# A change to a kernel

A Trainium2 kernel in raw Bass. Each change is traced through the code before it is run; then its result is given, and at the end why.

## The inputs

From the reference program:

~~~python
kernel_name = 'mk_seq_postln_d1_jaxref_r4_43dfb8'
~~~

The reference program's inputs, by name, type and shape:

~~~text
L0_attn_x: float32 [8, 1024, 256]
L0_attn_Wq: float32 [256, 1024]
L0_attn_bq: float32 [1024]
L0_attn_Wk: float32 [256, 1024]
L0_attn_bk: float32 [1024]
L0_attn_Wv: float32 [256, 1024]
L0_attn_bv: float32 [1024]
L0_attn_Wo: float32 [1024, 256]
L0_attn_bo: float32 [256]
L0_ffn_in_proj_w: float32 [768, 256]
L0_ffn_in_proj_b: float32 [768]
L0_ffn_out_proj_w: float32 [256, 256]
L0_ffn_out_proj_b: float32 [256]
L0_ffn_ln1_g: float32 [256]
L0_ffn_ln1_b: float32 [256]
L0_ffn_ln2_g: float32 [256]
L0_ffn_ln2_b: float32 [256]
L0_ffn_wg: float32 [256, 8]
L0_ffn_w1: float32 [8, 256, 1024]
L0_ffn_b1: float32 [8, 1024]
L0_ffn_w2: float32 [8, 1024, 256]
L0_ffn_b2: float32 [8, 256]
~~~

## The kernel

This version passes the check below. Parts that the changes do not touch are left out, as marked.

~~~python
from contextlib import ExitStack
import concourse.bass as bass
from concourse import mybir
F32 = mybir.dt.float32
BF16 = mybir.dt.bfloat16
ALU = mybir.AluOpType
ACT = mybir.ActivationFunctionType
AX = mybir.AxisListType
P = 128
B, S, D = 8, 1024, 256
NB = P // B
T = S // NB
CH = D // P
H, C = 16, 64
HID = H * C
HH = H // 2
HC = HH * C
MH = 4
E, FF = 8, 1024
FC = FF // P
CAP = B * S // E
EPS = 1e-5
NEG = -1e30
SPLIT = 52
ROWS = C - SPLIT
GROUPS = [(0, 4), (44, 8)] + [g for j in range(4, 24, 4) for g in ((j, 4), (44 - j, 4))]
NG = len(GROUPS)
SLOTS, VSLOTS = 4, 4
RB = 4
NRB = ROWS // RB
assert NG % SLOTS == 0 and NG % VSLOTS == 0 and ROWS == NG and sum(nj for _, nj in GROUPS) == SPLIT
FT = 4
def size(g):
    j0, nj = GROUPS[g]
    return nj * HH * (SPLIT - j0)
def slot_size(i, slots):
    return max(size(g) for g in range(i, NG, slots))
def build(nc, x, Wq, bq, Wk, bk, Wv, bv, Wo, bo, in_w, in_b, out_w, out_b, g1, be1, g2, be2, wg, w1, b1, w2, b2, out):
    with ExitStack() as ctx:
        def sb(name, shape, dt=F32):
            return ctx.enter_context(nc.sbuf_tensor("sb_" + name, shape, dt))
        def ps(name):
            return ctx.enter_context(nc.psum_tensor("ps_" + name, [P, 512], F32))
        def sems(names):
            return [ctx.enter_context(nc.semaphore(n)) for n in names.split()]
        wqkv = sb("wqkv", [P, CH, 3, HID])
# ... lines 47 to 51 left out
        BO = 3 * HID
        BV, BOUT, BE = BO + D, BO + 2 * D, BO + 3 * D
        NBIAS = BE + E * D
# ... lines 55 to 63 left out
        before = sb("before", [P, P], BF16)
        gains = sb("gains", [P, 4, D])
        scan_max = sb("scan_max", [P, HC])
        scan_min = sb("scan_min", [P, HC])
        first_of = sb("first_of", [P, E])
        NJ = max(nj for _, nj in GROUPS)
        causal = sb("causal", [P, NJ, NJ])
        minus_half = sb("minus_half", [P, FT])
        minus_later = sb("minus_later", [3, 2])
        x_in = sb("x_in", [P, D])
        xT = sb("xT", [P, CH, P])
# ... lines 75 to 80 left out
        ARENA = sum(slot_size(i, SLOTS) for i in range(SLOTS)) + sum(slot_size(i, VSLOTS) for i in range(VSLOTS))
        arena = sb("arena", [P, max(ARENA, 5 * 2048)])
# ... lines 83 to 107 left out
        var = sb("var", [P, 1])
        rstd = sb("rstd", [P, 1])
        chosen = sb("chosen", [P, T, E], BF16)
        keep = sb("keep", [P, T])
        keep4 = [sb(f"keep4_{i}", [P, FT]) for i in range(2)]
        st4 = sb("st4", [P, FT, 6])
        mv4 = sb("mv4", [P, FT, 2])
        var4 = sb("var4", [P, FT])
        rstd4 = sb("rstd4", [P, FT])
        prob, pv, at = [], [], 0
        for i in range(SLOTS):
            prob.append(arena[:, at:at + slot_size(i, SLOTS)])
# ... lines 120 to 130 left out
        bqk_raw = wide[3][0:4, 0:P]
        b2_raw = wide[4][0:3, :]
        bias_raw = prow[:].rearrange("p r h c -> p (r h c)")[0:3, 0:NBIAS]
        last = [wqkv[:, i, :, :].rearrange("p a n -> p (a n)").rearrange("p (f c d) -> p f c d", f=FT, c=3)
                for i in range(2)]
        q_ps = [ps("q0"), ps("q1")]
        v_ps = [ps("v0"), ps("v1")]
        acc_d, acc_n = ps("acc_d"), ps("acc_n")
        post, pre = ps("post"), ps("pre")
        scratch = nc.dram_tensor("scratch", [T, P, 3, D], F32, kind="Internal").ap()
# ... lines 141 to 157 left out
            "pv2_ps rden2_done o2_done o2T_ps o2T_sb out_ps y1_norm y1_gain y1_done y1_stored y1T_ps y1T_sb "
            "gate_ps lmax_done shifted_done lsum_done first_done fmax_done chosen_done gate_done "
            "moe_ps z_added z_stored")
        (rank_ps, rank_seq, keep_done, tiles_loaded0, tiles_loaded1, fin_seq, fin_var, fin_rstd, fin_out,
         out_stored0, out_stored1) = sems(
            "rank_ps rank_seq keep_done tiles_loaded0 tiles_loaded1 fin_seq fin_var fin_rstd fin_out "
            "out_stored0 out_stored1")
        loaded_e = [loaded_e0, loaded_e1]
        tiles_loaded = [tiles_loaded0, tiles_loaded1]
        out_stored = [out_stored0, out_stored1]
        xt = x.rearrange("l (t n) d -> t l n d", n=NB)
        outt = out.rearrange("l (t n) d -> t l n d", n=NB)
        def tile_of(ap, i):
            if isinstance(i, int):
                return ap[i]
            sub = ap[bass.ds(i, 1)]
            return sub.rearrange("a p c d -> (a p) c d")
        def by_head(ap, w=C):
            return ap.rearrange("p (h c) -> p h c", c=w)
        def group(buf, g):
            j0, nj = GROUPS[g]
            return buf[:, 0:size(g)].rearrange("p (j h i) -> p j h i", j=nj, h=HH)
        def row(ap):
            return ap.rearrange("(a n) -> a n", a=1)
        PLAN = {
# ... lines 183 to 187 left out
            "dve": [{3: ["fin"], 5: ["r"], 6: ["x2"], 7: ["pre_k"], 8: ["pre_q", "qk"], 9: ["pre_m"], 10: ["sc"]},
                    {0: ["pT"], 1: ["pv2"], 3: ["fin", "r2"], 4: ["y1"], 6: ["gate", "pre_k"], 7: ["pre_q", "gate_"],
                     8: ["pre_m", "moe0"], 10: ["moe1"]}],
            "pool": [{5: ["r"]}, {3: ["r2"]}],
        }
        def stages(eng, half, k, old, post_tile, next_half):
            for name in PLAN[eng][half].get(k, []):
                if next_half if name.startswith("pre") else old if name in ("fin", "at") else post_tile:
                    yield name
        def all_periods(eng, period):
            period(0, 0, new=True, old=False, post_tile=False, next_half=True)
            period(0, 1, new=True, old=True, post_tile=False, next_half=True)
            with eng.Fori(1, T - 1) as t:
                period(t, 0, new=True, old=True, post_tile=True, next_half=True)
                period(t, 1, new=True, old=True, post_tile=True, next_half=True)
            period(T - 1, 0, new=True, old=True, post_tile=True, next_half=True)
            period(T - 1, 1, new=True, old=True, post_tile=True, next_half=False)
            period(T, 0, new=False, old=True, post_tile=True, next_half=False)
            period(T, 1, new=False, old=False, post_tile=True, next_half=False)
        def behind(t, half, k, lag):
            if k >= lag:
                return t, half, k - lag
            return (t, 0, k - lag + NG) if half else (t - 1, 1, k - lag + NG)
        def halves(t, half):
            return t * 2 + half
        def nth(t, half, g):
            return t * (2 * NG) + (half * NG + g + 1)
        def wait(eng, sem, value):
            if not isinstance(value, int) or value > 0:
                eng.wait_ge(sem, value)
        block = ctx.enter_context(nc.Block())
        @block.sync
        def _(sp):
            for i, w in enumerate((Wq, Wk, Wv)):
                sp.dma_start(wqkv[:, :, i, :], w.rearrange("(c p) n -> p c n", p=P)).then_inc(loaded_w, 16)
            sp.dma_start(x_in[:], xt[0]).then_inc(x_loaded, 16)
            sp.dma_start(in_w_raw, in_w.rearrange("(r p) d -> p r d", p=P)).then_inc(loaded_raw, 16)
# ... lines 225 to 239 left out
            with sp.Fori(1, E // 2) as pair:
                for i in range(2):
                    e = pair * 2 + i
                    sp.wait_ge(we_ps, pair * 2 + (i - 1))
                    sp.dma_start(w1s[i], tile_of(w1.rearrange("e (c p) f -> e p c f", p=P), e)).then_inc(loaded_e[i], 16)
                    sp.dma_start(w2s[i], tile_of(w2.rearrange("e (c p) d -> e p c d", p=P), e)).then_inc(loaded_e[i], 16)
            def period(t, half, new, old, post_tile, next_half):
                if half == 0 and new and next_half and not (isinstance(t, int) and t == T - 1):
                    sp.wait_ge(xT_ps, t + 1)
                    sp.dma_start(x_in[:], tile_of(xt, t + 1)).then_inc(x_loaded, 16)
                if not post_tile:
                    return
                if half == 0:
                    wait(sp, r_done, t * 2 - 2)
                    sp.dma_start(x_res[:], tile_of(xt, t - 1)).then_inc(res_loaded, 16)
                    sp.wait_ge(x2_done, t)
                    sp.dma_start(tile_of(scratch, t - 1)[:, 0, :], x2[:]).then_inc(x2_stored, 16)
                else:
                    sp.wait_ge(y1_done, t)
                    sp.dma_start(tile_of(scratch, t - 1)[:, 1, :], y1[:]).then_inc(y1_stored, 16)
                    sp.wait_ge(z_added, t * 8)
                    sp.dma_start(tile_of(scratch, t - 1)[:, 2, :], z[:]).then_inc(z_stored, 16)
            all_periods(sp, period)
            sp.wait_ge(x2_stored, 16 * T)
            sp.wait_ge(y1_stored, 16 * T)
            sp.wait_ge(z_stored, 16 * T)
            sp.wait_ge(rank_ps, 3)
            def load(i, b):
                sp.dma_start(last[i].rearrange("p f c d -> p f (c d)"),
                             scratch[bass.ds(b * FT, FT)].rearrange("t p c d -> p t (c d)")).then_inc(tiles_loaded[i], 16)
            def store(i, b):
                sp.wait_ge(fin_out, b + 1)
                for f in range(FT):
                    sp.dma_start(tile_of(outt, b * FT + f), last[i][:, f, 0, :]).then_inc(out_stored[i], 16)
            load(0, 0)
            load(1, 1)
            with sp.Fori(0, T // FT // 2 - 1) as pair:
                for i in range(2):
                    store(i, pair * 2 + i)
                    sp.wait_ge(out_stored[i], pair * (16 * FT) + 16 * FT)
                    load(i, pair * 2 + (i + 2))
            for i in range(2):
                store(i, T // FT - 2 + i)
            for i in range(2):
                sp.wait_ge(out_stored[i], 16 * FT * (T // FT // 2))
        @block.gpsimd
        def _(pool):
            done = [0]
            def link(ins):
                ins.then_inc(pool_seq, 1)
                done[0] += 1
                pool.wait_ge(pool_seq, done[0])
            link(nc.gpsimd.memset(ident[:], 1.0))
            link(nc.gpsimd.affine_select(out=ident[:], in_=ident[:], compare_op=ALU.is_equal, fill=0.0, base=0,
                                         pattern=[[-1, P]], channel_multiplier=1))
            link(nc.gpsimd.memset(same_n[:], NEG))
            for l in range(-(B - 1), B):
                link(nc.gpsimd.affine_select(out=same_n[:], in_=same_n[:], compare_op=ALU.not_equal, fill=0.0,
                                             base=l * NB, pattern=[[-1, P]], channel_multiplier=1))
            blocks = [m[:].rearrange("p (l n) -> p l n", n=NB) for m in (entry, before)]
            link(nc.gpsimd.memset(entry[:], 1.0))
            link(nc.gpsimd.affine_select(out=blocks[0], in_=blocks[0], compare_op=ALU.is_ge, fill=0.0, base=0,
                                         pattern=[[-NB, B], [0, NB]], channel_multiplier=1))
            link(nc.gpsimd.affine_select(out=blocks[0], in_=blocks[0], compare_op=ALU.is_ge, fill=0.0, base=NB - 1,
                                         pattern=[[NB, B], [0, NB]], channel_multiplier=-1))
            link(nc.gpsimd.affine_select(out=earlier[:], in_=entry[:], compare_op=ALU.is_ge, fill=0.0, base=-1,
                                         pattern=[[1, P]], channel_multiplier=-1))
            link(nc.gpsimd.memset(before[:], 1.0))
            link(nc.gpsimd.affine_select(out=blocks[1], in_=blocks[1], compare_op=ALU.is_ge, fill=0.0, base=-1,
                                         pattern=[[NB, B], [0, NB]], channel_multiplier=-1))
            link(nc.gpsimd.memset(minus_later[:], -1.0))
            for part in range(2):
                link(nc.gpsimd.affine_select(out=minus_later[:, part:part + 1], in_=minus_later[:, part:part + 1],
                                             compare_op=ALU.is_ge, fill=0.0, base=-1 - part, pattern=[[0, 1]],
                                             channel_multiplier=1))
            link(nc.gpsimd.memset(minus_half[:], -0.5))
            link(nc.gpsimd.memset(causal[:], 0.0))
            link(nc.gpsimd.affine_select(out=causal[:], in_=causal[:], compare_op=ALU.is_ge, fill=NEG, base=0,
                                         pattern=[[-1, NJ], [1, NJ]], channel_multiplier=0))
            nc.gpsimd.memset(ones3[:], 1.0).then_inc(consts_ready, 1)
            pool.wait_ge(bias_ready, 2)
            nc.gpsimd.memset(prow[:], 0.0).then_inc(rows_zero, 1)
            def period(t, half, new, old, post_tile, next_half):
                for k in range(NG):
                    if new:
                        n, (j0, nj) = nth(t, half, k), GROUPS[k]
                        p = group(prob[k % SLOTS], k)
                        if k == 0:
                            pool.wait_ge(m_ready, halves(t, half) + 1)
                        pool.wait_ge(b_done, n)
                        nc.gpsimd.tensor_tensor(
                            p, p, by_head(negm[half][:])[:, :, j0:SPLIT].unsqueeze(1).broadcast_to([P, nj, HH, SPLIT - j0]),
                            ALU.add).then_inc(a_added, 1)
                        pool.wait_ge(a_added, n)
                        corner = p[:, :, :, 0:nj]
                        nc.gpsimd.tensor_tensor(corner, corner, causal[:, 0:nj, 0:nj].unsqueeze(2).broadcast_to([P, nj, HH, nj]),
                                                ALU.add).then_inc(a_done, 1)
                    for name in stages("pool", half, k, old, post_tile, next_half):
                        if name in ("r", "r2"):
                            pool.wait_ge(var_ready, t * 2 - (1 if name == "r" else 0))
                            nc.gpsimd.tensor_tensor(rstd[:], var[:], minus_half[:, 0:1], ALU.pow).then_inc(rstd_ready, 1)
            all_periods(pool, period)
            with pool.Fori(0, T // FT) as b:
                for i in range(2):
                    pool.wait_ge(fin_var, b * 2 + (i + 1))
                    nc.gpsimd.tensor_tensor(rstd4[:], var4[:], minus_half[:], ALU.pow).then_inc(fin_rstd, 1)
        @block.tensor
        def _(pe):
            mm = nc.tensor.matmul
# ... lines 349 to 384 left out
            def bias(bank, at, n):
                mm(bank[:, 0:n], ones3[:], bias3[:, at:at + n], start=True, stop=False)
            def project(bank, half, which):
                bias(bank, which * HID + half * HC, HC)
                for c in range(CH):
                    ins = mm(bank[:], xT[:, c, :], wqkv[:, c, which, half * HC:(half + 1) * HC], start=False, stop=(c == CH - 1))
                return ins
            def prepare(name, t, half):
                tn, hn = (t, 1) if half == 0 else (t + 1, 0)
                n = halves(tn, hn)
                if name == "pre_x":
                    pe.wait_ge(x_loaded, tn * 16 + 16)
                    wait(pe, k_sb, n)
                    for c in range(CH):
                        ins = nc.tensor.transpose(pre[:, c * P:(c + 1) * P], x_in[:, c * P:(c + 1) * P], ident[:])
                    ins.then_inc(xT_ps, 1)
                if name == "pre_k":
                    if hn == 0:
                        pe.wait_ge(xT_sb, tn + 1)
                    else:
                        wait(pe, z_added, t * 8 - 8)
                        wait(pe, k_sb, n)
                    project(pre, hn, 1).then_inc(k_ps, 1)
                if name == "pre_q":
                    wait(pe, qrow_ready, n - 1)
                    wait(pe, b_done, nth(t, half, 0) - 1)
                    wait(pe, m_ready, n - 1)
                    project(q_ps[hn], hn, 0).then_inc(q_ready, 1)
                if name == "pre_v":
                    wait(pe, e_done, nth(t, half, 0) - 1)
                    wait(pe, rowe_done, n * NRB - NRB)
                    project(v_ps[hn], hn, 2).then_inc(v_ready, 1)
            def sums(t, half, g, acc, buf, ready, done):
                pe.wait_ge(ready, nth(t, half, g))
                nj, j0 = GROUPS[g][1], GROUPS[g][0]
                for j in range(nj):
                    ins = mm(by_head(acc[:])[:, :, j0:SPLIT], ident[:], group(buf, g)[:, j], start=(g == 0 and j == 0),
                             stop=(g == NG - 1 and j == nj - 1), skip_group_check=True)
                ins.then_inc(done, 1)
            def denominators(t, half, g):
                if g == 0:
                    wait(pe, recip_done, halves(t, half))
                sums(t, half, g, acc_d, prob[g % SLOTS], p_done, d_done)
            def numerators(t, half, g):
                if g == 0:
                    wait(pe, finish_done, halves(t, half))
                sums(t, half, g, acc_n, pv[g % VSLOTS], e_done, f_done)
            def transposes(bank, src, n, done):
                for c in range(n):
                    ins = nc.tensor.transpose(bank[:, c * P:(c + 1) * P], src(c), ident[:])
                ins.then_inc(done, 1)
# ... lines 436 to 519 left out
                prepare(name, -1, 1)
            def period(t, half, new, old, post_tile, next_half):
                for k in range(NG):
                    if new if k >= 3 else old:
                        denominators(*behind(t, half, k, 3))
                    for name in stages("pe", half, k, old, post_tile, next_half):
                        prepare(name, t, half)
                        work(name, t, half)
                    if new if k >= 4 else old:
                        numerators(*behind(t, half, k, 4))
            all_periods(pe, period)
            pe.wait_ge(chosen_done, T)
            pe.wait_ge(m_ready, 2 * T)
            pe.wait_ge(e_done, 2 * T * NG)
            for m, bank in zip((earlier, entry, before), (q_ps[0], q_ps[1], v_ps[0])):
                mm(bank[:], m[:], chosen[:].rearrange("p t e -> p (t e)"), start=True, stop=True).then_inc(rank_ps, 1)
        @block.scalar
        def _(act):
# ... lines 538 to 562 left out
            def copy_out(ps_sem, n, dst, src, done):
                act.wait_ge(ps_sem, n)
                nc.scalar.copy(dst, src).then_inc(done, 1)
            def prepare(name, t, half):
                tn, hn = (t, 1) if half == 0 else (t + 1, 0)
                n = halves(tn, hn)
                if name == "pre_x":
                    copy_out(xT_ps, tn + 1, xT[:].rearrange("p c n -> p (c n)"), pre[:, 0:D], xT_sb)
                if name == "pre_k":
                    act.wait_ge(k_ps, n + 1)
                    wait(act, b_done, nth(t, half, 0) - 1)
                    wait(act, kscan, n * 2 - 2)
                    nc.scalar.mul(k8[hn][:], pre[:], 0.125).then_inc(k_sb, 1)
            def work(name, t):
                if name == "exp2":
                    act.wait_ge(max_done, t)
                    for h in range(MH):
                        ins = go(sc[:, h, :], sc[:, h, :], ACT.Exp, bias=nmx[:, h:h + 1], accum_out=den2[:, h:h + 1])
                    ins.then_inc(exp2_done, 1)
                if name == "x2":
                    copy_out(x2T_ps, t, x2T[:].rearrange("p c n -> p (c n)"), post[:, 0:D], x2T_sb)
                if name == "v2":
                    copy_out(v2_ps, t, v2[:], post[:, 0:D], v2_sb)
                if name == "pT":
                    copy_out(pT_ps, t, pT[:].rearrange("p h n -> p (h n)"), post[:], pT_sb)
                if name == "o2T":
                    copy_out(o2T_ps, t, o2T[:].rearrange("p c n -> p (c n)"), post[:, 0:D], o2T_sb)
                if name == "y1T":
                    copy_out(y1T_ps, t, y1T[:].rearrange("p c n -> p (c n)"), post[:, 0:D], y1T_sb)
                if name == "gate":
                    act.wait_ge(shifted_done, t)
                    go(expd[:], shifted[:], ACT.Exp, accum_out=lsum[:]).then_inc(lsum_done, 1)
            prepare("pre_x", -1, 1)
            prepare("pre_k", -1, 1)
            act.wait_ge(rows_zero, 1)
            def period(t, half, new, old, post_tile, next_half):
                for k in range(NG):
                    if new if k >= 1 else old:
                        te, he, g = behind(t, half, k, 1)
                        act.wait_ge(a_done, nth(te, he, g))
                        p = prob[g % SLOTS]
                        go(p, p, ACT.Exp).then_inc(p_done, 1) if size(g) == p.shape[1] else \
                            go(p[:, 0:size(g)], p[:, 0:size(g)], ACT.Exp).then_inc(p_done, 1)
                    if new:
                        n, i = halves(t, half), SPLIT + k
                        if k == 0:
                            act.wait_ge(k_sb, n + 1)
                            act.wait_ge(qrow_ready, n + 1)
                            act.wait_ge(m_ready, n + 1)
                            wait(act, finish_done, n - 1)
                        if k % RB == 0:
                            wait(act, rowf_done, n * NRB - NRB + (k // RB + 1))
                        for h in range(HH):
                            ins = go(prow[:, k, h, 0:i + 1], k8[half][:, h * C:h * C + i + 1], ACT.Exp,
                                     bias=negm[half][:, h * C + i:h * C + i + 1], scale=qrow[half][:, h, k:k + 1],
                                     accum_out=drow[half][:, h, k:k + 1])
                        ins.then_inc(row_done, 1)
                    for name in stages("act", half, k, old, post_tile, next_half):
                        if name == "at":
                            c0 = 4 * (1 - half)
                            if half == 1:
                                wait(act, wo_ps, t)
                            copy_out(at_ps, halves(t, half), attnT[:, c0:c0 + 4, :].rearrange("p c n -> p (c n)"), post[:], at_sb)
                        prepare(name, t, half)
                        work(name, t)
            all_periods(act, period)
        @block.vector
        def _(dve):
            tt, stt, ts = nc.vector.tensor_tensor, nc.vector.scalar_tensor_tensor, nc.vector.tensor_scalar
            done = [0]
            def link(ins):
                ins.then_inc(dve_seq, 1)
                done[0] += 1
                dve.wait_ge(dve_seq, done[0])
# ... lines 637 to 666 left out
            def prepare(name, t, half):
                tn, hn = (t, 1) if half == 0 else (t + 1, 0)
                n = halves(tn, hn)
                if name == "pre_k":
                    dve.wait_ge(k_sb, n + 1)
                    nc.vector.tensor_tensor_scan(kmax[:], scan_max[:], k8[hn][:], 0.0, ALU.add, ALU.max).then_inc(kscan, 1)
                    nc.vector.tensor_tensor_scan(kmin[:], scan_min[:], k8[hn][:], 0.0, ALU.add, ALU.min).then_inc(kscan, 1)
                if name == "pre_q":
                    dve.wait_ge(q_ready, n + 1)
                    wait(dve, row_done, n * ROWS - ROWS)
                    nc.vector.tensor_copy(qrow[hn][:], by_head(q_ps[hn][:])[:, :, SPLIT:C]).then_inc(qrow_ready, 1)
                    dve.wait_ge(kscan, n * 2 + 2)
                    for buf in (kmax, kmin):
                        stt(out=buf[:], in0=q_ps[hn][:], scalar=-1.0, in1=buf[:], op0=ALU.mult, op1=ALU.mult).then_inc(mprod, 1)
                if name == "pre_m":
                    dve.wait_ge(mprod, n * 2 + 2)
                    wait(dve, a_added, nth(t, half, 0) - 1)
                    tt(negm[hn][:], kmax[:], kmin[:], ALU.min).then_inc(m_ready, 1)
# ... lines 685 to 696 left out
            def times_v(t, half, g):
                (j0, nj), n = GROUPS[g], nth(t, half, g)
                w = SPLIT - j0
                if g == 0:
                    dve.wait_ge(v_ready, halves(t, half) + 1)
                dve.wait_ge(p_done, n)
                wait(dve, f_done, n - VSLOTS)
                tt(group(pv[g % VSLOTS], g), group(prob[g % SLOTS], g),
                   by_head(v_ps[half][:])[:, :, j0:j0 + nj].rearrange("p h j -> p j h").unsqueeze(3).broadcast_to([P, nj, HH, w]),
                   ALU.mult).then_inc(e_done, 1)
            def rows_times_v(t, half, b):
                dve.wait_ge(v_ready, halves(t, half) + 1)
                dve.wait_ge(row_done, halves(t, half) * ROWS + (b + 1) * RB)
                p = prow[:, b * RB:(b + 1) * RB]
                tt(p, p, by_head(v_ps[half][:]).unsqueeze(1).broadcast_to([P, RB, HH, C]), ALU.mult).then_inc(rowe_done, 1)
            def rows_sum(t, half, b):
                dve.wait_ge(rowe_done, halves(t, half) * NRB + (b + 1))
                nc.vector.tensor_reduce(nrow[:, :, b * RB:(b + 1) * RB].rearrange("p h r -> p r h"),
                                        prow[:, b * RB:(b + 1) * RB], AX.X, ALU.add).then_inc(rowf_done, 1)
# ... lines 716 to 722 left out
            def finish(t, half):
                n = halves(t, half)
                dve.wait_ge(recip_done, n)
                dve.wait_ge(f_done, n * NG)
                dve.wait_ge(rowf_done, n * NRB)
                wait(dve, at_ps, n - 1)
                tt(attn[:, :, 0:SPLIT], by_head(acc_n[:])[:, :, 0:SPLIT], rden[:, :, 0:SPLIT], ALU.mult)
                tt(attn[:, :, SPLIT:C], nrow[:], rden[:, :, SPLIT:C], ALU.mult).then_inc(finish_done, 1)
# ... lines 731 to 811 left out
            prepare("pre_k", -1, 1)
            prepare("pre_q", -1, 1)
            prepare("pre_m", -1, 1)
            def period(t, half, new, old, post_tile, next_half):
                for k in range(NG):
                    if new:
                        product(t, half, k)
                    if k == 1 and old:
                        rows_times_v(*behind(t, half, 0, 1)[:2], NRB - 1)
                    if k in (5, 9) and new:
                        rows_times_v(t, half, (k - 5) // 4)
                    if new if k >= 3 else old:
                        times_v(*behind(t, half, k, 3))
                    if k == 2 and old:
                        reciprocals(t, half)
                    if k == 2 and old:
                        rows_sum(*behind(t, half, 0, 1)[:2], NRB - 1)
                    if k in (6, 10) and new:
                        rows_sum(t, half, (k - 6) // 4)
                    for name in stages("dve", half, k, old, post_tile, next_half):
                        if name == "fin":
                            finish(t, half)
                        prepare(name, t, half)
                        work(name, t)
            all_periods(dve, period)
            done[0] = 0
            def rlink(ins):
                ins.then_inc(rank_seq, 1)
                done[0] += 1
                dve.wait_ge(rank_seq, done[0])
            def by_expert(ap):
                return ap.rearrange("p (t e) -> p e t", e=E)
            restart, count, total, rank = k8[0], kmax, kmin, k8[1]
# ... lines 845 to 852 left out
            rlink(tt(by_head(rank[:], T), by_head(rank[:], T), first[:].unsqueeze(2).broadcast_to([P, E, T]), ALU.add))
            rlink(stt(out=by_head(total[:], T), in0=by_head(rank[:], T), scalar=float(CAP),
                      in1=by_expert(chosen[:].rearrange("p t e -> p (t e)")), op0=ALU.is_lt, op1=ALU.mult))
            nc.vector.tensor_reduce(keep[:], total[:].rearrange("p (e t) -> p t e", e=E), AX.X, ALU.add).then_inc(keep_done, 1)
            dve.wait_ge(keep_done, 1)
            PER = 10
            with dve.Fori(0, T // FT // 2) as pair:
                for i in range(2):
                    b = pair * 2 + i
                    buf = last[i]
                    X, Y, Z = (buf[:, :, c, :] for c in range(3))
                    seq = [0]
                    def flink(ins):
                        ins.then_inc(fin_seq, 1)
                        seq[0] += 1
                        dve.wait_ge(fin_seq, b * PER + seq[0])
                    def stats(nth_time):
                        for f in range(FT):
                            ins = nc.vector.bn_stats(st4[:, f, :], Z[:, f, :])
                        flink(ins)
                        nc.vector.memset(var4[:], EPS)
                        for f in range(FT):
                            ins = nc.vector.bn_aggr(mv4[:, f, :], st4[:, f, :])
                        flink(ins)
                        tt(var4[:], mv4[:, :, 1], var4[:], ALU.add).then_inc(fin_var, 1)
                        dve.wait_ge(fin_rstd, b * 2 + nth_time)
                    dve.wait_ge(tiles_loaded[i], pair * 16 + 16)
                    flink(nc.vector.tensor_copy(keep4[i][:], keep[:, bass.ds(b * FT, FT)]))
                    for f in range(FT):
                        ins = stt(out=Z[:, f, :], in0=Z[:, f, :], scalar=keep4[i][:, f:f + 1], in1=Y[:, f, :],
                                  op0=ALU.mult, op1=ALU.add)
                    flink(ins)
                    stats(1)
                    for f in range(FT):
                        ins = ts(Z[:, f, :], Z[:, f, :], mv4[:, f, 0:1], rstd4[:, f:f + 1], ALU.subtract, ALU.mult)
                    flink(ins)
                    flink(tt(Z, Z, gains[:, 2, :].unsqueeze(1).broadcast_to([P, FT, D]), ALU.mult))
                    flink(tt(Z, Z, gains[:, 3, :].unsqueeze(1).broadcast_to([P, FT, D]), ALU.add))
                    flink(tt(Z, Z, X, ALU.add))
                    stats(2)
                    for f in range(FT):
                        ins = ts(X[:, f, :], Z[:, f, :], mv4[:, f, 0:1], rstd4[:, f:f + 1], ALU.subtract, ALU.mult)
                    ins.then_inc(fin_out, 1)
_INS = ["L0_attn_x", "L0_attn_Wq", "L0_attn_bq", "L0_attn_Wk", "L0_attn_bk", "L0_attn_Wv", "L0_attn_bv", "L0_attn_Wo",
        "L0_attn_bo", "L0_ffn_in_proj_w", "L0_ffn_in_proj_b", "L0_ffn_out_proj_w", "L0_ffn_out_proj_b", "L0_ffn_ln1_g",
        "L0_ffn_ln1_b", "L0_ffn_ln2_g", "L0_ffn_ln2_b", "L0_ffn_wg", "L0_ffn_w1", "L0_ffn_b1", "L0_ffn_w2", "L0_ffn_b2"]
def kernel(**inputs):
# ... lines 900 to 905 left out
    for name in _INS:
        a = _np.ascontiguousarray(inputs[name])
        arrays[f"in_{name}_dram"] = a
        args.append(nc.dram_tensor(f"in_{name}_dram", a.shape, _mybir.dt.from_np(a.dtype), kind="ExternalInput").ap())
    args.append(nc.dram_tensor("out_0_dram", (B, S, D), _mybir.dt.float32, kind="ExternalOutput").ap())
# ... lines 911 to 914 left out
~~~

## The check

Each version is built for the chip and then run in the instruction-level simulator with its race detector on. The run must end, and the outputs must be finite and agree with the reference within bounds. A version can fail by a data race, a semaphore race, a deadlock, NaN or inf, wrong values, a read of memory that it has not written, or a refusal by the build. The simulator fills memory that was never written with NaN and refuses most reads of bytes that still belong to an earlier tile. The race detector takes semaphore waits and drains, with what follows from them, as order. Queue order serves between TensorE's matmuls and transposes, except in the row-tile case below; on another engine it does not order a compute instruction's write after an earlier compute instruction's read, whatever the distance. It also counts as data races, when nothing orders them, two engines on one PSUM bank and 32-partition quadrant, reads included; two matmuls from different row tiles of one tiling mode into one bank and quadrant; and two Pool instructions in which different Q7 cores both read or both write the same 16 partitions, the cores being counted from each operand's start partition. A wait on an engine's compute instruction covers its earlier compute instructions. Most reads of SBUF or PSUM bytes last written under another tensor's name are refused, padding included.

## Change 1, to the kernel above

~~~diff
--- before.py
+++ after.py
@@ -29,7 +29,8 @@
 RB = 4
 NRB = ROWS // RB
 assert NG % SLOTS == 0 and NG % VSLOTS == 0 and ROWS == NG and sum(nj for _, nj in GROUPS) == SPLIT
-FT = 4
+FT = 2
+NBAT, NBUF = T // FT, 8
 def size(g):
     j0, nj = GROUPS[g]
     return nj * HH * (SPLIT - j0)
@@ -68,7 +69,7 @@
         first_of = sb("first_of", [P, E])
         NJ = max(nj for _, nj in GROUPS)
         causal = sb("causal", [P, NJ, NJ])
-        minus_half = sb("minus_half", [P, FT])
+        minus_half = sb("minus_half", [P, 2 * FT])
         minus_later = sb("minus_later", [3, 2])
         x_in = sb("x_in", [P, D])
         xT = sb("xT", [P, CH, P])
@@ -108,12 +109,13 @@
         var = sb("var", [P, 1])
         rstd = sb("rstd", [P, 1])
         chosen = sb("chosen", [P, T, E], BF16)
-        keep = sb("keep", [P, T])
-        keep4 = [sb(f"keep4_{i}", [P, FT]) for i in range(2)]
-        st4 = sb("st4", [P, FT, 6])
-        mv4 = sb("mv4", [P, FT, 2])
-        var4 = sb("var4", [P, FT])
-        rstd4 = sb("rstd4", [P, FT])
+        keep = sb("keep", [P, T + FT])
+        keep_b = [sb(f"keep_b_{i}", [P, FT]) for i in range(2)]
+        stats = sb("stats", [P, 2, FT, 6])
+        mean_var = [sb(f"mean_var_{i}", [P, 2, FT, 2]) for i in range(2)]
+        varf = [sb(f"varf_{i}", [P, 2, FT]) for i in range(2)]
+        rstdf = [sb(f"rstdf_{i}", [P, 2, FT]) for i in range(2)]
+        shiftf = [sb(f"shiftf_{i}", [P, 2, FT]) for i in range(2)]
         prob, pv, at = [], [], 0
         for i in range(SLOTS):
             prob.append(arena[:, at:at + slot_size(i, SLOTS)])
@@ -131,8 +133,10 @@
         bqk_raw = wide[3][0:4, 0:P]
         b2_raw = wide[4][0:3, :]
         bias_raw = prow[:].rearrange("p r h c -> p (r h c)")[0:3, 0:NBIAS]
-        last = [wqkv[:, i, :, :].rearrange("p a n -> p (a n)").rearrange("p (f c d) -> p f c d", f=FT, c=3)
-                for i in range(2)]
+        def batches(ap):
+            return [ap[:, i * FT * 3 * D:(i + 1) * FT * 3 * D].rearrange("p (f c d) -> p f c d", f=FT, c=3)
+                    for i in range(NBUF // 2)]
+        last = batches(wqkv[:].rearrange("p c w n -> p (c w n)")) + batches(arena)
         q_ps = [ps("q0"), ps("q1")]
         v_ps = [ps("v0"), ps("v1")]
         acc_d, acc_n = ps("acc_d"), ps("acc_n")
@@ -158,13 +162,11 @@
             "pv2_ps rden2_done o2_done o2T_ps o2T_sb out_ps y1_norm y1_gain y1_done y1_stored y1T_ps y1T_sb "
             "gate_ps lmax_done shifted_done lsum_done first_done fmax_done chosen_done gate_done "
             "moe_ps z_added z_stored")
-        (rank_ps, rank_seq, keep_done, tiles_loaded0, tiles_loaded1, fin_seq, fin_var, fin_rstd, fin_out,
-         out_stored0, out_stored1) = sems(
-            "rank_ps rank_seq keep_done tiles_loaded0 tiles_loaded1 fin_seq fin_var fin_rstd fin_out "
-            "out_stored0 out_stored1")
+        (rank_ps, rank_seq, keep_done, fin_seq, fin_var, fin_rstd, fin_shift, fin_norm1, fin_gain, fin_y2, fin_out) = sems(
+            "rank_ps rank_seq keep_done fin_seq fin_var fin_rstd fin_shift fin_norm1 fin_gain fin_y2 fin_out")
         loaded_e = [loaded_e0, loaded_e1]
-        tiles_loaded = [tiles_loaded0, tiles_loaded1]
-        out_stored = [out_stored0, out_stored1]
+        tiles_loaded = [ctx.enter_context(nc.semaphore(f"tiles_loaded{i}")) for i in range(NBUF)]
+        out_stored = [ctx.enter_context(nc.semaphore(f"out_stored{i}")) for i in range(NBUF)]
         xt = x.rearrange("l (t n) d -> t l n d", n=NB)
         outt = out.rearrange("l (t n) d -> t l n d", n=NB)
         def tile_of(ap, i):
@@ -188,6 +190,7 @@
             "dve": [{3: ["fin"], 5: ["r"], 6: ["x2"], 7: ["pre_k"], 8: ["pre_q", "qk"], 9: ["pre_m"], 10: ["sc"]},
                     {0: ["pT"], 1: ["pv2"], 3: ["fin", "r2"], 4: ["y1"], 6: ["gate", "pre_k"], 7: ["pre_q", "gate_"],
                      8: ["pre_m", "moe0"], 10: ["moe1"]}],
+            "dve_early": [{}, {}],
             "pool": [{5: ["r"]}, {3: ["r2"]}],
         }
         def stages(eng, half, k, old, post_tile, next_half):
@@ -215,6 +218,23 @@
         def wait(eng, sem, value):
             if not isinstance(value, int) or value > 0:
                 eng.wait_ge(sem, value)
+        def kinds(s):
+            lo = 1 if isinstance(s, int) and s >= NBAT else 0
+            hi = 1 if isinstance(s, int) and s < 2 else 2
+            return slice(lo, hi)
+        def last_pass(eng, step, end):
+            for i in range(NBUF):
+                step(i, i)
+            with eng.Fori(1, NBAT // NBUF) as turn:
+                for i in range(NBUF):
+                    step(turn * NBUF + i, i)
+            for s in range(NBAT, end):
+                step(s, s % NBUF)
+        def wait_normalised(eng, s):
+            if isinstance(s, int) and s < 0:
+                return
+            eng.wait_ge(fin_norm1, min(s + 1, NBAT) if isinstance(s, int) else s + 1)
+            wait(eng, fin_out, s - 1)
         block = ctx.enter_context(nc.Block())
         @block.sync
         def _(sp):
@@ -244,6 +264,14 @@
                     sp.dma_start(w1s[i], tile_of(w1.rearrange("e (c p) f -> e p c f", p=P), e)).then_inc(loaded_e[i], 16)
                     sp.dma_start(w2s[i], tile_of(w2.rearrange("e (c p) d -> e p c d", p=P), e)).then_inc(loaded_e[i], 16)
             def period(t, half, new, old, post_tile, next_half):
+                if isinstance(t, int) and t == T and half == 0:
+                    sp.wait_ge(v_ready, 2 * T)
+                    sp.wait_ge(q_ready, 2 * T)
+                    sp.wait_ge(x2_stored, 16 * (T - 1))
+                    sp.wait_ge(y1_stored, 16 * (T - 1))
+                    sp.wait_ge(z_stored, 16 * (T - 1))
+                    for i in range(NBUF // 2):
+                        load(i, i)
                 if half == 0 and new and next_half and not (isinstance(t, int) and t == T - 1):
                     sp.wait_ge(xT_ps, t + 1)
                     sp.dma_start(x_in[:], tile_of(xt, t + 1)).then_inc(x_loaded, 16)
@@ -259,29 +287,44 @@
                     sp.dma_start(tile_of(scratch, t - 1)[:, 1, :], y1[:]).then_inc(y1_stored, 16)
                     sp.wait_ge(z_added, t * 8)
                     sp.dma_start(tile_of(scratch, t - 1)[:, 2, :], z[:]).then_inc(z_stored, 16)
+            def load(i, b):
+                src = scratch[b * FT:(b + 1) * FT] if isinstance(b, int) else scratch[bass.ds(b * FT, FT)]
+                sp.dma_start(last[i].rearrange("p f c d -> p f (c d)"),
+                             src.rearrange("t p c d -> p t (c d)")).then_inc(tiles_loaded[i], 16)
+            def store(i, b):
+                sp.wait_ge(fin_out, b + 1)
+                for f in range(FT):
+                    sp.dma_start(tile_of(outt, b * FT + f), last[i][:, f, 0, :]).then_inc(out_stored[i], 16)
             all_periods(sp, period)
             sp.wait_ge(x2_stored, 16 * T)
             sp.wait_ge(y1_stored, 16 * T)
             sp.wait_ge(z_stored, 16 * T)
-            sp.wait_ge(rank_ps, 3)
-            def load(i, b):
-                sp.dma_start(last[i].rearrange("p f c d -> p f (c d)"),
-                             scratch[bass.ds(b * FT, FT)].rearrange("t p c d -> p t (c d)")).then_inc(tiles_loaded[i], 16)
-            def store(i, b):
-                sp.wait_ge(fin_out, b + 1)
-                for f in range(FT):
-                    sp.dma_start(tile_of(outt, b * FT + f), last[i][:, f, 0, :]).then_inc(out_stored[i], 16)
-            load(0, 0)
-            load(1, 1)
-            with sp.Fori(0, T // FT // 2 - 1) as pair:
-                for i in range(2):
-                    store(i, pair * 2 + i)
-                    sp.wait_ge(out_stored[i], pair * (16 * FT) + 16 * FT)
-                    load(i, pair * 2 + (i + 2))
-            for i in range(2):
-                store(i, T // FT - 2 + i)
-            for i in range(2):
-                sp.wait_ge(out_stored[i], 16 * FT * (T // FT // 2))
+            sp.wait_ge(d_done, 2 * T * NG)
+            sp.wait_ge(f_done, 2 * T * NG)
+            for i in range(NBUF // 2, NBUF):
+                load(i, i)
+            for b in range(NBUF):
+                store(b, b)
+                if b > 0:
+                    sp.wait_ge(out_stored[b - 1], 16 * FT)
+                    load(b - 1, b - 1 + NBUF)
+            with sp.Fori(1, NBAT // NBUF - 1) as turn:
+                for i in range(NBUF):
+                    if i == 0:
+                        store(0, turn * NBUF)
+                        sp.wait_ge(out_stored[NBUF - 1], turn * (16 * FT))
+                        load(NBUF - 1, turn * NBUF + (NBUF - 1))
+                    else:
+                        store(i, turn * NBUF + i)
+                        sp.wait_ge(out_stored[i - 1], turn * (16 * FT) + 16 * FT)
+                        load(i - 1, turn * NBUF + (i - 1 + NBUF))
+            for i in range(NBUF):
+                store(i, NBAT - NBUF + i)
+                if i == 0:
+                    sp.wait_ge(out_stored[NBUF - 1], (NBAT // NBUF - 1) * 16 * FT)
+                    load(NBUF - 1, NBAT - 1)
+            for i in range(NBUF):
+                sp.wait_ge(out_stored[i], 16 * FT * (NBAT // NBUF))
         @block.gpsimd
         def _(pool):
             done = [0]
@@ -339,10 +382,19 @@
                             pool.wait_ge(var_ready, t * 2 - (1 if name == "r" else 0))
                             nc.gpsimd.tensor_tensor(rstd[:], var[:], minus_half[:, 0:1], ALU.pow).then_inc(rstd_ready, 1)
             all_periods(pool, period)
-            with pool.Fori(0, T // FT) as b:
-                for i in range(2):
-                    pool.wait_ge(fin_var, b * 2 + (i + 1))
-                    nc.gpsimd.tensor_tensor(rstd4[:], var4[:], minus_half[:], ALU.pow).then_inc(fin_rstd, 1)
+            def step(s, i):
+                pool.wait_ge(fin_var, s + 1)
+                wait_normalised(pool, s - 2)
+                k = kinds(s)
+                nc.gpsimd.tensor_tensor(rstdf[i % 2][:, k], varf[i % 2][:, k],
+                                        minus_half[:].rearrange("p (k f) -> p k f", k=2)[:, k], ALU.pow).then_inc(fin_rstd, 1)
+                if k.start == 0:
+                    z_b = last[i][:, :, 2, :]
+                    pool.wait_ge(fin_norm1, s + 1)
+                    nc.gpsimd.tensor_tensor(z_b, z_b, gains[:, 2, :].unsqueeze(1).broadcast_to([P, FT, D]), ALU.mult).then_inc(fin_gain, 1)
+                    pool.wait_ge(fin_gain, s + 1)
+                    nc.gpsimd.tensor_tensor(z_b, z_b, gains[:, 3, :].unsqueeze(1).broadcast_to([P, FT, D]), ALU.add).then_inc(fin_y2, 1)
+            last_pass(pool, step, NBAT + 2)
         @block.tensor
         def _(pe):
             mm = nc.tensor.matmul
@@ -520,12 +572,14 @@
                 prepare(name, -1, 1)
             def period(t, half, new, old, post_tile, next_half):
                 for k in range(NG):
+                    if k == 3 and old:
+                        numerators(*behind(t, half, k, 4))
                     if new if k >= 3 else old:
                         denominators(*behind(t, half, k, 3))
                     for name in stages("pe", half, k, old, post_tile, next_half):
                         prepare(name, t, half)
                         work(name, t, half)
-                    if new if k >= 4 else old:
+                    if k != 3 and (new if k >= 4 else old):
                         numerators(*behind(t, half, k, 4))
             all_periods(pe, period)
             pe.wait_ge(chosen_done, T)
@@ -597,12 +651,6 @@
             act.wait_ge(rows_zero, 1)
             def period(t, half, new, old, post_tile, next_half):
                 for k in range(NG):
-                    if new if k >= 1 else old:
-                        te, he, g = behind(t, half, k, 1)
-                        act.wait_ge(a_done, nth(te, he, g))
-                        p = prob[g % SLOTS]
-                        go(p, p, ACT.Exp).then_inc(p_done, 1) if size(g) == p.shape[1] else \
-                            go(p[:, 0:size(g)], p[:, 0:size(g)], ACT.Exp).then_inc(p_done, 1)
                     if new:
                         n, i = halves(t, half), SPLIT + k
                         if k == 0:
@@ -625,7 +673,22 @@
                             copy_out(at_ps, halves(t, half), attnT[:, c0:c0 + 4, :].rearrange("p c n -> p (c n)"), post[:], at_sb)
                         prepare(name, t, half)
                         work(name, t)
+                    if new if k >= 1 else old:
+                        te, he, g = behind(t, half, k, 1)
+                        act.wait_ge(a_done, nth(te, he, g))
+                        p = prob[g % SLOTS]
+                        go(p, p, ACT.Exp).then_inc(p_done, 1) if size(g) == p.shape[1] else \
+                            go(p[:, 0:size(g)], p[:, 0:size(g)], ACT.Exp).then_inc(p_done, 1)
             all_periods(act, period)
+            def step(s, i):
+                act.wait_ge(fin_shift, s + 1)
+                for kind in range(2)[kinds(s)]:
+                    z_b, out_b = last[(i - 2 * kind) % NBUF][:, :, 2, :], last[(i - 2 * kind) % NBUF][:, :, 2 - 2 * kind, :]
+                    for f in range(FT):
+                        ins = go(out_b[:, f], z_b[:, f], ACT.Identity, bias=shiftf[i % 2][:, kind, f:f + 1],
+                                 scale=rstdf[i % 2][:, kind, f:f + 1])
+                    ins.then_inc(fin_out if kind else fin_norm1, 1)
+            last_pass(act, step, NBAT + 2)
         @block.vector
         def _(dve):
             tt, stt, ts = nc.vector.tensor_tensor, nc.vector.scalar_tensor_tensor, nc.vector.tensor_scalar
@@ -812,6 +875,12 @@
             prepare("pre_k", -1, 1)
             prepare("pre_q", -1, 1)
             prepare("pre_m", -1, 1)
+            def run_stages(plan, t, half, k, old, post_tile, next_half):
+                for name in stages(plan, half, k, old, post_tile, next_half):
+                    if name == "fin":
+                        finish(t, half)
+                    prepare(name, t, half)
+                    work(name, t)
             def period(t, half, new, old, post_tile, next_half):
                 for k in range(NG):
                     if new:
@@ -820,6 +889,7 @@
                         rows_times_v(*behind(t, half, 0, 1)[:2], NRB - 1)
                     if k in (5, 9) and new:
                         rows_times_v(t, half, (k - 5) // 4)
+                    run_stages("dve_early", t, half, k, old, post_tile, next_half)
                     if new if k >= 3 else old:
                         times_v(*behind(t, half, k, 3))
                     if k == 2 and old:
@@ -828,11 +898,7 @@
                         rows_sum(*behind(t, half, 0, 1)[:2], NRB - 1)
                     if k in (6, 10) and new:
                         rows_sum(t, half, (k - 6) // 4)
-                    for name in stages("dve", half, k, old, post_tile, next_half):
-                        if name == "fin":
-                            finish(t, half)
-                        prepare(name, t, half)
-                        work(name, t)
+                    run_stages("dve", t, half, k, old, post_tile, next_half)
             all_periods(dve, period)
             done[0] = 0
             def rlink(ins):
@@ -853,46 +919,52 @@
             rlink(tt(by_head(rank[:], T), by_head(rank[:], T), first[:].unsqueeze(2).broadcast_to([P, E, T]), ALU.add))
             rlink(stt(out=by_head(total[:], T), in0=by_head(rank[:], T), scalar=float(CAP),
                       in1=by_expert(chosen[:].rearrange("p t e -> p (t e)")), op0=ALU.is_lt, op1=ALU.mult))
-            nc.vector.tensor_reduce(keep[:], total[:].rearrange("p (e t) -> p t e", e=E), AX.X, ALU.add).then_inc(keep_done, 1)
+            nc.vector.memset(keep[:, T:], 0.0)
+            nc.vector.tensor_reduce(keep[:, 0:T], total[:].rearrange("p (e t) -> p t e", e=E), AX.X, ALU.add).then_inc(keep_done, 1)
             dve.wait_ge(keep_done, 1)
-            PER = 10
-            with dve.Fori(0, T // FT // 2) as pair:
-                for i in range(2):
-                    b = pair * 2 + i
-                    buf = last[i]
-                    X, Y, Z = (buf[:, :, c, :] for c in range(3))
-                    seq = [0]
-                    def flink(ins):
-                        ins.then_inc(fin_seq, 1)
-                        seq[0] += 1
-                        dve.wait_ge(fin_seq, b * PER + seq[0])
-                    def stats(nth_time):
-                        for f in range(FT):
-                            ins = nc.vector.bn_stats(st4[:, f, :], Z[:, f, :])
-                        flink(ins)
-                        nc.vector.memset(var4[:], EPS)
-                        for f in range(FT):
-                            ins = nc.vector.bn_aggr(mv4[:, f, :], st4[:, f, :])
-                        flink(ins)
-                        tt(var4[:], mv4[:, :, 1], var4[:], ALU.add).then_inc(fin_var, 1)
-                        dve.wait_ge(fin_rstd, b * 2 + nth_time)
-                    dve.wait_ge(tiles_loaded[i], pair * 16 + 16)
-                    flink(nc.vector.tensor_copy(keep4[i][:], keep[:, bass.ds(b * FT, FT)]))
+            LINKS = 3
+            def keep_of(s, i):
+                nc.vector.tensor_copy(keep_b[i % 2][:], keep[:, s * FT:(s + 1) * FT] if isinstance(s, int) else
+                                      keep[:, bass.ds(s * FT, FT)])
+            def step(s, i):
+                k = kinds(s)
+                seq = [0]
+                def flink(ins):
+                    ins.then_inc(fin_seq, 1)
+                    seq[0] += 1
+                    dve.wait_ge(fin_seq, s * LINKS + seq[0])
+                if not isinstance(s, int) or s > 0:
+                    j, kb = (i - 1) % 2, kinds(s - 1)
+                    dve.wait_ge(fin_rstd, s)
+                    wait_normalised(dve, s - 3)
+                    stt(out=shiftf[j][:, kb], in0=mean_var[j][:, kb, :, 0], scalar=-1.0, in1=rstdf[j][:, kb],
+                        op0=ALU.mult, op1=ALU.mult).then_inc(fin_shift, 1)
+                if isinstance(s, int) and s == NBAT + 2:
+                    return
+                if k.start == 0:
+                    dve.wait_ge(tiles_loaded[i], 16 if isinstance(s, int) else (s - i) * (16 // NBUF) + 16)
                     for f in range(FT):
-                        ins = stt(out=Z[:, f, :], in0=Z[:, f, :], scalar=keep4[i][:, f:f + 1], in1=Y[:, f, :],
-                                  op0=ALU.mult, op1=ALU.add)
-                    flink(ins)
-                    stats(1)
+                        ins = stt(out=last[i][:, f, 2, :], in0=last[i][:, f, 2, :], scalar=keep_b[i % 2][:, f:f + 1],
+                                  in1=last[i][:, f, 1, :], op0=ALU.mult, op1=ALU.add)
+                if k.stop == 2:
+                    dve.wait_ge(fin_y2, s - 1)
+                    before = last[(i - 2) % NBUF]
+                    ins = tt(before[:, :, 2, :], before[:, :, 2, :], before[:, :, 0, :], ALU.add)
+                flink(ins)
+                for kind in range(2)[k]:
                     for f in range(FT):
-                        ins = ts(Z[:, f, :], Z[:, f, :], mv4[:, f, 0:1], rstd4[:, f:f + 1], ALU.subtract, ALU.mult)
-                    flink(ins)
-                    flink(tt(Z, Z, gains[:, 2, :].unsqueeze(1).broadcast_to([P, FT, D]), ALU.mult))
-                    flink(tt(Z, Z, gains[:, 3, :].unsqueeze(1).broadcast_to([P, FT, D]), ALU.add))
-                    flink(tt(Z, Z, X, ALU.add))
-                    stats(2)
+                        ins = nc.vector.bn_stats(stats[:, kind, f, :], last[(i - 2 * kind) % NBUF][:, f, 2, :])
+                flink(ins)
+                nc.vector.memset(varf[i % 2][:], EPS)
+                for kind in range(2)[k]:
                     for f in range(FT):
-                        ins = ts(X[:, f, :], Z[:, f, :], mv4[:, f, 0:1], rstd4[:, f:f + 1], ALU.subtract, ALU.mult)
-                    ins.then_inc(fin_out, 1)
+                        ins = nc.vector.bn_aggr(mean_var[i % 2][:, kind, f, :], stats[:, kind, f, :])
+                flink(ins)
+                tt(varf[i % 2][:, k], mean_var[i % 2][:, k, :, 1], varf[i % 2][:, k], ALU.add).then_inc(fin_var, 1)
+                if k.start == 0:
+                    keep_of(s + 1, i + 1)
+            keep_of(0, 0)
+            last_pass(dve, step, NBAT + 3)
 _INS = ["L0_attn_x", "L0_attn_Wq", "L0_attn_bq", "L0_attn_Wk", "L0_attn_bk", "L0_attn_Wv", "L0_attn_bv", "L0_attn_Wo",
         "L0_attn_bo", "L0_ffn_in_proj_w", "L0_ffn_in_proj_b", "L0_ffn_out_proj_w", "L0_ffn_out_proj_b", "L0_ffn_ln1_g",
         "L0_ffn_ln1_b", "L0_ffn_ln2_g", "L0_ffn_ln2_b", "L0_ffn_wg", "L0_ffn_w1", "L0_ffn_b1", "L0_ffn_w2", "L0_ffn_b2"]
~~~

### Trace

1. Hunks in order.
   - FT 4→2, NBAT=32, NBUF=8 (T=64).
   - `minus_half` doubles, `keep` becomes [P,66], and `keep_b`, `stats`, `mean_var`, `varf`, `rstdf`, `shiftf` arrive.
   - `last` becomes 4 buffers in `wqkv` and 4 in `arena`. Finish semaphores change; `tiles_loaded` and `out_stored` become 8 each.
   - Helpers `kinds`, `last_pass`, `wait_normalised` arrive, with an empty plan `dve_early`.
   - SP: early loads in period T, new load/store rotation, `rank_ps` wait gone.
   - Pool: pow, gain and offset per step. PE: numerators before denominators at k=3.
   - ACT: group Exp moves to the end of iteration k, and a normalise pass is added.
   - DVE: stages in a helper; the last pass is pipelined over steps 0..34.

2. Shapes. One batch is 2·3·256 = 1536 floats. `wqkv` holds 2·3·1024 = 6144 = 4·1536. `arena` holds at least 10240, so 6144 fits. Growth of the small tensors is tens of bytes per partition. Each buffer stays under its own tensor name.

3. Early loads into `wqkv`: is a projection still reading? SP waits `v_ready` and `q_ready` at 2T=128, whose last increments come from n=127. PE waits cover earlier PE instructions. The K projection's place in the PE plan is left out, though DVE's plan takes pre_k before pre_q. Scratch tiles 0..7 are covered by the three stored waits at 16·63, reached by stores SP issued through period T-1. No store is then in flight, so the counts are exact.

4. Loads into `arena`: NG=12, so nth(63,1,11)=1536=2·T·NG. `sp.wait_ge(d_done, 2 * T * NG)` covers PE's prob reads. The same count on `f_done` covers pv reads and, through `e_done`, DVE's prob reads.

5. SP rotation.
   - First turn: store b=0..7, loads of batches 8..14 into buffers 0..6.
   - turn=1: load(7,15) after `out_stored[7]`≥32, then batches 16..22. turn=2: batch 23, then 24..30.
   - Tail: `out_stored[7]`≥96, load(7,31).
   - DVE's `(s - i) * 2 + 16` gives 32 at turn 1 and 64 at turn 3, matching the loads. The final 128 matches four turns of two stores. Buffers have separate semaphores, and reload follows the full store count, so no wait is met by another load.

6. Counts of the pipeline. ACT step s raises `fin_norm1` to s+1, and `fin_out` to s-1 for batch s-2, so `store` waiting b+1 is right. DVE step s+1 raises `fin_shift` to s+1, which ACT step s awaits; step 34 supplies the last one, 34. Pool's y2 for batch s-2 gives s-1, which DVE step s awaits; at 33 that is 32. `fin_rstd`≥s is met by pow of step s-1. Each wait points at work that does not need the waiter, so this pass has no cycle.

7. Double buffers.
   - `rstdf[i%2]`: Pool's `wait_normalised(pool, s - 2)` asks `fin_norm1`≥s-1 and `fin_out`≥s-3, exactly ACT step s-2. DVE's shift read precedes `fin_var` s+1.
   - `shiftf`: `wait_normalised(dve, s - 3)` is ACT step s-3, its last reader.
   - `varf`: memset at s follows `fin_rstd`≥s.
   - `mean_var` and `stats`: earlier DVE readers are covered by the flinks in between.
   - Reuse closes here.

8. Moved Exp on ACT. DVE times_v at k needs group k-3, which ACT issues at iteration k-2, so the move leaves slack. At k=0 the row work waits `rowf_done` for block 0 of the former half, raised at DVE k=6 of that half, before the pending group matters. At k=8 it needs rows_sum at DVE k=2, whose times_v needs ACT k=0. No visible cycle results; ACT's and PE's plans are left out.

9. PE at k=3: numerators of g=11 wait `e_done` from DVE k=2. DVE reaches that with ACT iteration 0, and the old condition (`old`) is preserved. The accumulators are separate banks.

10. Operands. Pool's three ops touch SBUF only. `gains` reaches Pool through `fin_var`, after DVE, its earlier user. ACT's Identity computes rstd·z + (-mean·rstd), the right affine. `keep[:, T:]` is memset, so `keep_of(32)` reads written bytes, and the `keep_done` wait covers that memset.

11. `keep_b`: the old code had `flink(nc.vector.tensor_copy(keep4[i][:], ...))`, a copy with increment and wait. The new `keep_of` is a bare `tensor_copy` with no increment. Does a later wait cover it before its reader?
   - First trip: `keep_of(0, 0)` writes `keep_b[0]`, then step 0 skips the shift branch. The only wait is `tiles_loaded[0]`≥16, raised by a DMA SP issued in period T with no dependence on this copy. The next DVE instruction is the stt with `scalar=keep_b[i % 2][:, f:f + 1]`.
   - So a write is followed directly by a pointer-scalar read of the same bytes on VectorE, with no semaphore between.
   - The Trainium skill's VectorE page says the per-op drain does not make a same-engine read after write safe, and reports a [P,1] statistic read stale by the next op's scalar operand.

12. Later trips: `keep_of(s+1, i+1)` follows the `fin_var` tt of step s. Step s+1 waits `fin_rstd`≥s+1, whose cause is that tt, issued before the copy, so the copy is not covered. `wait_normalised` and `tiles_loaded` lead back to still older work. A shift stt stands between, which on silicon removes the measured staleness, but it is not a wait. The flink comes only after the reader. The write-after-read side is closed by step s's flinks.

13. Remaining RAW pairs on DVE in the steps: stt and tt to bn_stats, bn_stats to bn_aggr, memset and bn_aggr to tt, and bn_aggr to the next step's shift stt, each have a flink. The copy alone lacks one.

14. Weighing: counts, slots and loads close. The open place is `keep_b`, certain by program text at step 0 and recurring each step. The detector takes semaphore waits and drains as order, and none stands there. Values might still come out right, but the unordered write and read come first. The forecast is a data race on `keep_b`; the doubt is whether the detector accepts VectorE queue order for a read after a write.

Verdict before the run: it fails with a data race (chance of passing: 30 in 100).

### Result

The version failed with a data race.

~~~text
RaceCondition: Single-core race (core 0)
READ(sb_keep_b_0) without proper synchronization with prior op WRITE(sb_keep_b_0) which is DVE instruction #7338, but this READ is only synchronized with DVE instructions through #7337.
Prior Instruction I-4758 : DVE TensorCopy wait:S[keep_done]>=1 out=[dt.float32@sb_keep_b_0_set:[[2, 128], [1, 2]]] in=[dt.float32@sb_keep_set:[[66, 128], [1, 2]]] 
Current Instruction I-4760 : DVE TensorScalarPtr wait:S[tiles_loaded0]>=16 out=[dt.float32@sb_wqkv_set+512:[[6144, 128], [1, 256]]] in=[dt.float32@sb_wqkv_set+512:[[6144, 128], [1, 256]], dt.float32@sb_keep_b_0_set:[[2, 128], [1, 1]], dt.float32@sb_wqkv_set+256:[[6144, 128], [1, 256]]] op0=AluOpType.mult reverse0=False op1=AluOpType.add reverse1=False apply_transpose=False is_tensor_scalar_addr=False is_scalar_tensor_tensor=True is_tensor_tensor_scan=False negate_second_output=False 
~~~

## Trying a fix

Step 11 found it: WRITE(sb_keep_b_0), DVE instruction #7338, is `keep_of(0, 0)` (I-4758), and the read is step 0's stt (I-4760), synchronized only through #7337. Its `tiles_loaded0` wait covers no copy. Step 12's later trips need the same missing increment and wait.

~~~diff
--- before.py
+++ after.py
@@ -926,5 +926,5 @@
             def keep_of(s, i):
                 nc.vector.tensor_copy(keep_b[i % 2][:], keep[:, s * FT:(s + 1) * FT] if isinstance(s, int) else
-                                      keep[:, bass.ds(s * FT, FT)])
+                                      keep[:, bass.ds(s * FT, FT)]).then_inc(keep_done, 1)
             def step(s, i):
                 k = kinds(s)
@@ -944,4 +944,5 @@
                 if k.start == 0:
                     dve.wait_ge(tiles_loaded[i], 16 if isinstance(s, int) else (s - i) * (16 // NBUF) + 16)
+                    dve.wait_ge(keep_done, s + 2)
                     for f in range(FT):
                         ins = stt(out=last[i][:, f, 2, :], in0=last[i][:, f, 2, :], scalar=keep_b[i % 2][:, f:f + 1],
~~~

`keep_done` is 1 after the reduce and gains one per copy. Step s has copies 0 to s behind it, so s + 2 is exactly reached, in the unrolled turn and in the loop. The next copy follows that wait, so its increment cannot race. No semaphore or space is added. The remaining risk is a second fault later in the new pass, or a left-out user of `keep_done`; the printed counts and buffer reuse close. Chance of passing: 86 in 100.

The patched version passed the check.

The pass confirms the cause: the increment on each copy and `dve.wait_ge(keep_done, s + 2)` order it before the `stt`, though the patched version was not run on a chip. The patch cures the fault at step 0 and on the later trips alike. It gives up only the freedom to start an `stt` before its copy completes. The run also settles the doubt about a left-out user of `keep_done`, as far as the check sees. The printed code shows no other place to mend.

## Why change 1 failed

The rule comes from the message and from the Trainium skill's VectorE page: on VectorE, issue order alone does not make a read after write safe. Before the change, the `flink` around the `keep4` copy gave it an increment and a wait ahead of its reader.

On a chip the scalar could be read stale: the page measured, on trn2, a [P,1] statistic read stale as the next op's per-partition scalar. This exact pair was not run there.

The trace in hindsight. The forecast before the first run was right. Step 11 decided it, and step 12 extended it to the later trips.

A harmless slip stands in step 1: "`minus_half` doubles". The old width was FT = 4 and the new is 2·FT = 2·2 = 4, so it is unchanged.

The result settles step 14's doubt: the detector does not accept VectorE queue order for a read after a write. Step 12's claim that the same gap recurs on later trips was not tested alone, since the failing run stopped at `sb_keep_b_0` in step 0; the wait in the patched version covers those trips too.

Steps 3, 8 and 9 lean in part on left-out plan or work lines. The trace named no second fault, and the patched version showed none.

To carry over. When a VectorE pipeline is rewritten and an instruction that had an increment and wait becomes bare, check for a wait on it, or on a later VectorE compute instruction, or for an explicit drain, before any instruction reads its result, whether as a per-partition scalar or as a tensor. Begin with the first trip, where a skipped branch may leave only a DMA wait.
